# A change to a kernel

A Trainium2 kernel in raw Bass. Each change is traced through the code before it is run; then its result is given, and at the end why.

## The inputs

From the reference program:

~~~python
kernel_name = 'mk_rec_standalone_d1_rec_acb1f1'
_drawn_inputs = setup_inputs
def setup_inputs(seed: int = 0):
    np.random.seed(seed)
    _w = jnp.asarray
    def _rec_inputs():
        import jax
        import jax.numpy as jnp
        _rk = jax.random.key(seed)
        r_input_emb = -7.10856e-05 + 0.999911 * jax.random.normal(jax.random.fold_in(_rk, 1), (16384, 64, 64), jnp.float32)
        return r_input_emb
    r_input_emb = _rec_inputs()
    def _L0_rec_setup():
        import jax, jax.numpy as jnp
        import numpy as np
        EPS = 1e-08
        def _split_heads(x, H):
            B, F, E = x.shape
            return x.reshape(B, F, H, E // H).transpose(2, 0, 1, 3)
        key = jax.random.key(seed)
        ks = jax.random.split(key, 6)
        B, F, E = (16384, 64, 64)
        s = 1.0 / np.sqrt(E)
        return {'input_emb': jax.random.normal(ks[0], (B, F, E), jnp.float32), 'QW': jax.random.normal(ks[1], (E, E), jnp.float32) * s, 'Qb': jnp.zeros((E,), jnp.float32), 'KW': jax.random.normal(ks[2], (E, E), jnp.float32) * s, 'Kb': jnp.zeros((E,), jnp.float32), 'VW': jax.random.normal(ks[3], (E, E), jnp.float32) * s, 'Vb': jnp.zeros((E,), jnp.float32), 'RW': jax.random.normal(ks[4], (E, E), jnp.float32) * s, 'Rb': jnp.zeros((E,), jnp.float32), 'gamma': jnp.ones((E,), jnp.float32), 'beta': jnp.zeros((E,), jnp.float32), 'num_head': 2}
    _L0_rec_all = _L0_rec_setup()
    _L0_rec_in = {k: v for k, v in _L0_rec_all.items() if k in ('QW', 'Qb', 'KW', 'Kb', 'VW', 'Vb', 'RW', 'Rb', 'gamma', 'beta', )}
    del _L0_rec_all
    return {
        "r_input_emb": r_input_emb,
        "L0_rec_QW": _L0_rec_in["QW"],
        "L0_rec_Qb": _L0_rec_in["Qb"],
        "L0_rec_KW": _L0_rec_in["KW"],
        "L0_rec_Kb": _L0_rec_in["Kb"],
        "L0_rec_VW": _L0_rec_in["VW"],
        "L0_rec_Vb": _L0_rec_in["Vb"],
        "L0_rec_RW": _L0_rec_in["RW"],
        "L0_rec_Rb": _L0_rec_in["Rb"],
        "L0_rec_gamma": _L0_rec_in["gamma"],
        "L0_rec_beta": _L0_rec_in["beta"],
    }
def setup_inputs(seed=0):
    import zlib
    import numpy as np
    out = dict(_drawn_inputs(seed))
    spreads = {'L0_rec_Qb': (0.0, 0.8),
     'L0_rec_Kb': (0.0, 0.8),
     'L0_rec_Vb': (0.0, 0.1),
     'L0_rec_Rb': (0.0, 0.1),
     'L0_rec_gamma': (1.0, 0.2),
     'L0_rec_beta': (0.0, 0.1)}
    factors = {}
    for name, (base, spread) in spreads.items():
        noise = np.random.default_rng([zlib.crc32(name.encode()), seed]).standard_normal(out[name].shape)
        drawn = base * np.exp(spread * noise) if base else spread * noise
        out[name] = jnp.asarray(drawn.astype(out[name].dtype))
    for name, factor in factors.items():
        out[name] = (out[name] * factor).astype(out[name].dtype)
    return out
~~~

## The kernel

This version passes the check below. Lines that stand in the diff are not repeated here, as marked.

~~~python
from contextlib import ExitStack
import concourse.bass as bass
from concourse import mybir
ALU = mybir.AluOpType
ACT = mybir.ActivationFunctionType
AX_X = mybir.AxisListType.X
BF16 = mybir.dt.bfloat16
F32 = mybir.dt.float32
P = 128
F = 64
E = 64
# ... lines 12 to 22 stand in the diff
    n_batch, _, _ = x.shape
    n_chunks = n_batch * F // CHUNK
# ... lines 25 to 104 stand in the diff
        attn_ready = sem("attn_ready")
        recip_done = sem("recip_done")
        attn_normed = sem("attn_normed")
        y_added = sem("y_added")
        stats_done = sem("stats_done")
        moments_done = sem("moments_done")
        var_eps_done = sem("var_eps_done")
        rstd_done = sem("rstd_done")
        centred_done = sem("centred_done")
        normed_done = sem("normed_done")
# ... lines 115 to 146 stand in the diff
            load(2, 0)
            sp.wait_ge(xt_ready, 2)
            load(3, 1)
            with sp.Fori(0, n_chunks // 2 - 2) as pair:
                c = 2 * pair
                for k in range(2):
                    sp.wait_ge(xt_ready, c + k + 3)
                    load(c + k + 4, k)
                    store(c + k, k)
# ... lines 156 to 193 stand in the diff
                                   eps_all[:, :].unsqueeze(2), ALU.add).then_inc(var_eps_done, 1)
                pool.wait_ge(var_eps_done, c + 1)
                pool.tensor_tensor(rstd[:, :], var_eps[:, :], minus_half[:, :], ALU.pow).then_inc(rstd_done, 1)
                pool.tensor_tensor(centred[:, :, :], y[slot][:, :, :], mean, ALU.subtract).then_inc(centred_done, 1)
                pool.wait_ge(centred_done, c + 1)
                pool.wait_ge(rstd_done, c + 1)
                pool.tensor_tensor(normed[:, :, :], centred[:, :, :],
                                   rstd[:, :].unsqueeze(2).to_broadcast(whole),
                                   ALU.mult).then_inc(normed_done, 1)
                pool.wait_ge(normed_done, c + 1)
                pool.tensor_tensor(scaled[:, :, :], normed[:, :, :],
                                   gamma_all[:, :].unsqueeze(1).to_broadcast(whole),
                                   ALU.mult).then_inc(scaled_done, 1)
# ... lines 207 to 213 stand in the diff
                add_beta(c, c)
# ... lines 215 to 221 stand in the diff
            act.wait_ge(const_made, 2)
# ... lines 223 to 228 stand in the diff
                    last = nc.scalar.activation(
                        q_t[:, :, h, :], front[1 - par][:, :].rearrange("k (n q) -> k n q", n=NB), ACT.Relu,
                        bias=q_bias_masked[:, h:h + 1], scale=head_mask[:, h:h + 1])
# ... lines 232 to 273 stand in the diff
                step(2 * pair + 2, 0)
# ... lines 275 to 470 stand in the diff
            step(0, 0, "first")
            step(1, 1, "early")
            step(2, 0, "middle")
            with pe.Fori(1, n_chunks // 2 - 1) as pair:
# ... lines 475 to 482 stand in the diff
    import numpy as _np
    import concourse.bacc as _bacc
    from concourse import mybir as _mybir
    from concourse.bass_utils import run_bass_kernel_spmd as _run
    nc = _bacc.Bacc("TRN2", target_bir_lowering=False, num_devices=1)
    arrays, args = {}, []
    for name in _INS:
        a = _np.ascontiguousarray(inputs[name])
        arrays[f"in_{name}_dram"] = a
        args.append(nc.dram_tensor(f"in_{name}_dram", a.shape, _mybir.dt.from_np(a.dtype), kind="ExternalInput").ap())
    out = nc.dram_tensor("out_0_dram", arrays["in_r_input_emb_dram"].shape, _mybir.dt.float32, kind="ExternalOutput").ap()
    rec_attention(nc, *args, out)
    r = _run(nc, [arrays], core_ids=[0])
    return r.results[0]["out_0_dram"]
~~~

## The check

Each version is built for the chip and then run in the instruction-level simulator with its race detector on. The run must end, and the outputs must be finite and agree with the reference within bounds. A version can fail by a data race, a semaphore race, a deadlock, NaN or inf, wrong values, a read of memory that it has not written, or a refusal by the build. The simulator fills memory that was never written with NaN and refuses most reads of bytes that still belong to an earlier tile.

## Change 1, to the kernel above

~~~diff
--- before.py
+++ after.py
@@ -12,11 +12,13 @@
 H = 2
 DH = E // H
 G = 2
-T = 4
-GT = G * T
-COLS = T * P
+NB = 8
+COLS = NB * F
 CHUNK = G * COLS
-NB = COLS // F
+T = COLS // P
+U = 2
+NU = NB // U
+VR = 2 * E
 VW = DH + 1
 EPS = 1e-08
 def rec_attention(nc, x, qw, qb, kw, kb, vw, vb, rw, rb, gamma, beta, out):
@@ -25,80 +27,70 @@
     assert n_chunks * CHUNK == n_batch * F and n_chunks % 2 == 0 and n_chunks >= 4
     scale = float(DH) ** -0.5
     x_view = x.rearrange("b f e -> (b f) e").rearrange("(c g t p) e -> c g p t e", g=G, t=T, p=P)
-    out_view = out.rearrange("b f e -> (b f) e").rearrange("(c n p) e -> c p n e", n=GT, p=P)
+    out_view = out.rearrange("b f e -> (b f) e").rearrange("(c g n q) e -> c g q n e", g=G, n=NB, q=F)
     with ExitStack() as ctx:
         def sb(name, shape, dt=F32):
             return ctx.enter_context(nc.sbuf_tensor(name, shape, dt))
-        def bank(name, dt=F32):
-            return ctx.enter_context(nc.psum_tensor(name, [P, 512 if dt == F32 else 1024], dt))
+        def bank(name):
+            return ctx.enter_context(nc.psum_tensor(name, [P, 512], F32))
         def sem(name):
             return ctx.enter_context(nc.semaphore(name))
         ident = sb("ident", [P, P])
-        ident_bf = sb("ident_bf", [P, P], BF16)
         wq = sb("wq", [P, P])
         wk = sb("wk", [P, P])
-        wvr = sb("wvr", [P, G, 2 * E])
+        wvr = sb("wvr", [P, VR])
         head_mask = sb("head_mask", [P, H])
         q_bias = sb("q_bias", [P, 1])
         q_bias_masked = sb("q_bias_masked", [P, H])
         k_bias = sb("k_bias", [P, 1])
-        vr_bias_in = sb("vr_bias_in", [1, 2 * E])
-        vr_bias_f32 = sb("vr_bias_f32", [1, 4, 2 * E])
-        vr_bias_rest = sb("vr_bias_rest", [1, 2, 4 * 2 * E])
-        vr_bias_part = sb("vr_bias_part", [1, 2, 4 * 2 * E], BF16)
-        vr_bias = sb("vr_bias", [P, 4 * 2 * E], BF16)
-        bias_rows = sb("bias_rows", [P, P], BF16)
-        max_select = sb("max_select", [P, COLS], BF16)
-        eps_all = sb("eps_all", [P, GT])
-        minus_half = sb("minus_half", [P, GT])
+        vr_bias = sb("vr_bias", [P, VR])
+        eps_all = sb("eps_all", [P, NB])
+        minus_half = sb("minus_half", [P, NB])
         gamma_all = sb("gamma_all", [P, E])
         beta_all = sb("beta_all", [P, E])
         x_in = [sb(f"x_in{i}", [P, T, G, E]) for i in range(2)]
         xt = sb("xt", [P, COLS])
+        xt_split = sb("xt_split", [P, NB, G, F])
         q_t = sb("q_t", [P, NB, H, F])
-        k_t = sb("k_t", [P, COLS])
-        vr = [sb(f"vr{i}", [P, T, G, 4, VW]) for i in range(2)]
-        row_max = [sb(f"row_max{g}", [P, NB]) for g in range(G)]
-        neg_max = [sb(f"neg_max{g}", [P, 2 * NB], BF16) for g in range(G)]
-        neg_max_t = [sb(f"neg_max_t{g}", [P, P], BF16) for g in range(G)]
-        probs = [sb(f"probs{g}", [P, COLS]) for g in range(G)]
-        probs_t = [sb(f"probs_t{g}", [P, COLS]) for g in range(G)]
-        recip = [sb(f"recip{g}", [P, T, H]) for g in range(G)]
-        attn = [sb(f"attn{g}", [P, T, E]) for g in range(G)]
-        y = [sb(f"y{i}", [P, GT, E]) for i in range(2)]
-        stats = sb("stats", [P, GT, 6])
-        moments = [sb(f"moments{i}", [P, GT, 2]) for i in range(2)]
-        var_eps = sb("var_eps", [P, GT])
-        rstd = sb("rstd", [P, GT])
-        centred = sb("centred", [P, GT, E])
-        normed = sb("normed", [P, GT, E])
-        scaled = sb("scaled", [P, GT, E])
-        y_out = [sb(f"y_out{i}", [P, GT, E]) for i in range(2)]
+        k_t = sb("k_t", [P, NB, G, F])
+        vr_raw = [sb(f"vr_raw{u}", [P, NU, VR]) for u in range(U)]
+        vr = [sb(f"vr{i}", [P, NB, 4, VW]) for i in range(2)]
+        row_max = [sb(f"row_max{u}", [P, NU * G]) for u in range(U)]
+        shifted = [sb(f"shifted{u}", [P, NU * G, F]) for u in range(U)]
+        probs = [sb(f"probs{u}", [P, NU, P]) for u in range(U)]
+        probs_t = [sb(f"probs_t{u}", [P, NU, H, F]) for u in range(U)]
+        recip = [sb(f"recip{u}", [P, NU, H]) for u in range(U)]
+        attn = [sb(f"attn{u}", [P, NU, E]) for u in range(U)]
+        y = [sb(f"y{i}", [P, NB, E]) for i in range(2)]
+        stats = sb("stats", [P, NB, 6])
+        moments = [sb(f"moments{i}", [P, NB, 2]) for i in range(2)]
+        var_eps = sb("var_eps", [P, NB])
+        rstd = sb("rstd", [P, NB])
+        centred = sb("centred", [P, NB, E])
+        normed = sb("normed", [P, NB, E])
+        scaled = sb("scaled", [P, NB, E])
+        y_out = [sb(f"y_out{i}", [P, NB, E]) for i in range(2)]
         front = [bank(f"front{i}") for i in range(2)]
-        score = [bank(f"score{g}") for g in range(G)]
-        turned = [bank(f"turned{g}") for g in range(G)]
-        turned_bf = [t[:, :].bitcast(BF16) for t in turned]
-        attn_ps = [bank(f"attn_ps{g}") for g in range(G)]
+        score = [bank(f"score{u}") for u in range(U)]
+        turned = [bank(f"turned{u}") for u in range(U)]
+        attn_ps = [bank(f"attn_ps{u}") for u in range(U)]
+        const_zeroed = sem("const_zeroed")
         const_loaded = sem("const_loaded")
-        const_zeroed = sem("const_zeroed")
         const_made = sem("const_made")
-        bias_step = sem("bias_step")
         x_loaded = [sem(f"x_loaded{i}") for i in range(2)]
         xt_ready = sem("xt_ready")
         xt_copied = sem("xt_copied")
+        xt_split_copied = sem("xt_split_copied")
         q_ready = sem("q_ready")
         q_copied = sem("q_copied")
         k_ready = sem("k_ready")
         k_copied = sem("k_copied")
         vr_ready = sem("vr_ready")
+        vr_biased = sem("vr_biased")
         vr_copied = sem("vr_copied")
         scores_ready = sem("scores_ready")
         max_found = sem("max_found")
-        max_high = sem("max_high")
-        max_split = sem("max_split")
-        max_turned = sem("max_turned")
-        max_t_copied = sem("max_t_copied")
-        shifted_ready = sem("shifted_ready")
+        shift_done = sem("shift_done")
         exp_done = sem("exp_done")
         probs_turned = sem("probs_turned")
         probs_t_copied = sem("probs_t_copied")
@@ -115,32 +107,30 @@
         scaled_done = sem("scaled_done")
         result_done = sem("result_done")
         stored = [sem(f"stored{i}") for i in range(2)]
-        N_CONST_DMAS = 6 * G + 4
+        N_CONST_DMAS = 8 * G + 2
         block = ctx.enter_context(nc.Block())
         @block.sync
         def _(sp):
             sp.wait_ge(const_zeroed, 1)
-            n = 0
             for g in range(G):
                 r = slice(g * E, (g + 1) * E)
                 for dst, src in (
-                    (wq[r, r], qw), (wk[r, r], kw), (wvr[r, g, 0:E], vw), (wvr[r, g, E:2 * E], rw),
+                    (wq[r, r], qw), (wk[r, r], kw), (wvr[r, 0:E], vw), (wvr[r, E:VR], rw),
                     (q_bias[r, :], qb.rearrange("(e o) -> e o", o=1)),
                     (k_bias[r, :], kb.rearrange("(e o) -> e o", o=1)),
+                    (vr_bias[r, 0:E], vb.partition_broadcast(E)),
+                    (vr_bias[r, E:VR], rb.partition_broadcast(E)),
                 ):
                     sp.dma_start(dst, src).then_inc(const_loaded, 16)
-                    n += 1
-            sp.dma_start(vr_bias_in[:, 0:E], vb.rearrange("(o e) -> o e", o=1)).then_inc(const_loaded, 16)
-            sp.dma_start(vr_bias_in[:, E:2 * E], rb.rearrange("(o e) -> o e", o=1)).then_inc(const_loaded, 16)
             sp.dma_start(gamma_all[:, :], gamma.partition_broadcast(P)).then_inc(const_loaded, 16)
             sp.dma_start(beta_all[:, :], beta.partition_broadcast(P)).then_inc(const_loaded, 16)
-            assert n + 4 == N_CONST_DMAS
             def load(c, slot):
                 for g in range(G):
                     sp.dma_start(x_in[slot][:, :, g, :], x_view[c, g]).then_inc(x_loaded[slot], 16)
             def store(c, slot):
                 sp.wait_ge(result_done, c + 1)
-                sp.dma_start(out_view[c], y_out[slot][:, :, :]).then_inc(stored[slot], 16)
+                for g in range(G):
+                    sp.dma_start(out_view[c, g], y_out[slot][g * F:(g + 1) * F, :, :]).then_inc(stored[slot], 16)
             load(0, 0)
             load(1, 1)
             sp.wait_ge(xt_ready, 1)
@@ -156,38 +146,29 @@
             for c in range(n_chunks - 4, n_chunks):
                 store(c, c % 2)
             for k in range(2):
-                sp.wait_ge(stored[k], 16 * (n_chunks // 2))
+                sp.wait_ge(stored[k], 32 * (n_chunks // 2))
         @block.gpsimd
         def _(pool):
-            for m in (wq, wk, wvr, ident, ident_bf, vr_bias, bias_rows, max_select, neg_max_t[0], neg_max_t[1]):
-                flat = m[:, :, :] if m is wvr else m[:, :]
-                last = nc.gpsimd.memset(flat, 0.0)
+            for m in (wq, wk, ident, xt_split, q_t, k_t):
+                last = nc.gpsimd.memset(m[:], 0.0)
             last.then_inc(const_zeroed, 1)
             pool.wait_ge(const_zeroed, 1)
-            for m in (ident, ident_bf):
-                nc.gpsimd.affine_select(out=m[:, :], in_=m[:, :], compare_op=ALU.not_equal, fill=1.0, base=0,
-                                        pattern=[[-1, P]], channel_multiplier=1)
-            sel = max_select[:, :].rearrange("p (j k) -> p j k", j=NB)
-            for part in range(2):
-                last = nc.gpsimd.affine_select(out=sel, in_=sel, compare_op=ALU.not_equal, fill=1.0,
-                                               base=-part * NB, pattern=[[-1, NB], [0, F]], channel_multiplier=1)
-                last.then_inc(const_zeroed, 1)
-                pool.wait_ge(const_zeroed, 2 + part)
-            for row in (0, 32, 64):
-                nc.gpsimd.memset(bias_rows[row:row + 1, :], 1.0)
-            for q in range(4):
+            nc.gpsimd.affine_select(out=ident[:, :], in_=ident[:, :], compare_op=ALU.not_equal, fill=1.0, base=0,
+                                    pattern=[[-1, P]], channel_multiplier=1).then_inc(const_zeroed, 1)
+            pool.wait_ge(const_zeroed, 2)
+            for q in range(P // DH):
                 for h in range(H):
                     last = nc.gpsimd.memset(head_mask[q * DH:(q + 1) * DH, h:h + 1], 1.0 if q % H == h else 0.0)
             last.then_inc(const_zeroed, 1)
-            pool.wait_ge(const_zeroed, 4)
+            pool.wait_ge(const_zeroed, 3)
             nc.gpsimd.memset(eps_all[:, :], EPS)
             nc.gpsimd.memset(minus_half[:, :], -0.5)
             for i in range(2):
-                last = nc.gpsimd.memset(vr[i][:, :, :, :, :], 1.0)
+                last = nc.gpsimd.memset(vr[i][:], 1.0)
             last.then_inc(const_made, 1)
-            pool.wait_ge(const_loaded, 16 * (N_CONST_DMAS))
+            pool.wait_ge(const_loaded, 16 * N_CONST_DMAS)
             def finish(c, slot):
-                whole = [P, GT, E]
+                whole = [P, NB, E]
                 mean = moments[slot][:, :, 0:1].to_broadcast(whole)
                 pool.wait_ge(moments_done, c + 1)
                 pool.tensor_tensor(var_eps[:, :].unsqueeze(2), moments[slot][:, :, 1:2],
@@ -207,7 +188,7 @@
                 pool.wait_ge(scaled_done, c + 1)
             def add_beta(c, slot):
                 pool.tensor_tensor(y_out[slot][:, :, :], scaled[:, :, :],
-                                   beta_all[:, :].unsqueeze(1).to_broadcast([P, GT, E]),
+                                   beta_all[:, :].unsqueeze(1).to_broadcast([P, NB, E]),
                                    ALU.add).then_inc(result_done, 1)
             for c in range(2):
                 finish(c, c)
@@ -215,7 +196,7 @@
             with pool.Fori(1, n_chunks // 2) as pair:
                 for k in range(2):
                     finish(2 * pair + k, k)
-                    pool.wait_ge(stored[k], 16 * pair)
+                    pool.wait_ge(stored[k], 32 * pair)
                     add_beta(2 * pair + k, k)
         @block.scalar
         def _(act):
@@ -223,6 +204,11 @@
             def copy_xt(c, par):
                 act.wait_ge(xt_ready, c + 1)
                 nc.scalar.activation(xt[:, :], front[par][:, :], ACT.Copy).then_inc(xt_copied, 1)
+                for g in range(G):
+                    r = slice(g * E, (g + 1) * E)
+                    last = nc.scalar.activation(xt_split[r, :, g, :],
+                                                front[par][r, :].rearrange("k (n q) -> k n q", n=NB), ACT.Copy)
+                last.then_inc(xt_split_copied, 1)
             def relu_q(c, par):
                 act.wait_ge(q_ready, c + 1)
                 for h in range(H):
@@ -232,42 +218,49 @@
                 last.then_inc(q_copied, 1)
             def relu_k(c, par):
                 act.wait_ge(k_ready, c + 1)
-                nc.scalar.activation(k_t[:, :], front[par][:, :], ACT.Relu,
-                                     bias=k_bias[:, 0:1]).then_inc(k_copied, 1)
-            def relu_vr(c, u, par):
-                act.wait_ge(vr_ready, 2 * c + u + 1)
+                for g in range(G):
+                    r = slice(g * E, (g + 1) * E)
+                    last = nc.scalar.activation(k_t[r, :, g, :],
+                                                front[par][r, :].rearrange("k (n q) -> k n q", n=NB), ACT.Relu,
+                                                bias=k_bias[r, 0:1])
+                last.then_inc(k_copied, 1)
+            def relu_vr(c, u, par, fresh):
+                act.wait_ge(vr_biased, 2 * c + u + 1)
+                if not fresh:
+                    act.wait_ge(attn_ready, 2 * (c - 2) + u + 1)
+                    act.wait_ge(y_added, 2 * (c - 2) + u + 1)
                 nc.scalar.activation(
-                    vr[par][:, 2 * u:2 * u + 2, :, :, 0:DH],
-                    front[(par + 3 + u) % 2][:, :].rearrange("p (t g b d) -> p t g b d", t=2, g=G, b=4),
-                    ACT.Relu).then_inc(vr_copied, 1)
-            def exps(c, g):
-                act.wait_ge(shifted_ready, 2 * c + g + 1)
-                nc.scalar.activation(probs[g][:, :], score[g][:, :], ACT.Exp, scale=scale).then_inc(exp_done, 1)
-            def copy_probs_t(c, g):
-                act.wait_ge(probs_turned, 2 * c + g + 1)
-                nc.scalar.activation(probs_t[g][:, :], turned[g][:, :], ACT.Copy).then_inc(probs_t_copied, 1)
+                    vr[par][:, u * NU:(u + 1) * NU, :, 0:DH],
+                    vr_raw[u][:, :, :].rearrange("p n (b d) -> p n b d", b=4), ACT.Relu).then_inc(vr_copied, 1)
+            def exps(c, u):
+                act.wait_ge(shift_done, 2 * c + u + 1)
+                nc.scalar.activation(probs[u][:, :, :].rearrange("p n (g k) -> p (n g) k", g=G), shifted[u][:, :, :],
+                                     ACT.Exp, scale=scale).then_inc(exp_done, 1)
+            def copy_probs_t(c, u):
+                act.wait_ge(probs_turned, 2 * c + u + 1)
+                nc.scalar.activation(probs_t[u][:, :, :, :].rearrange("p n h q -> p (n h q)"), turned[u][:, :],
+                                     ACT.Copy).then_inc(probs_t_copied, 1)
             def step(c, par, first=False, last=False):
-                if not last:
-                    copy_xt(c + 1, 1 - par)
+                nxt = 1 - par
+                if not last:
+                    copy_xt(c + 1, nxt)
                 exps(c, 0)
                 if not last:
-                    relu_q(c + 1, 1 - par)
+                    relu_q(c + 1, nxt)
                 exps(c, 1)
+                if not last:
+                    relu_k(c + 1, nxt)
                 copy_probs_t(c, 0)
                 if not last:
-                    relu_k(c + 1, 1 - par)
+                    relu_vr(c + 1, 0, nxt, first)
                 copy_probs_t(c, 1)
                 if not last:
-                    if not first:
-                        act.wait_ge(attn_ready, 2 * c)
-                        act.wait_ge(y_added, 2 * c)
-                    relu_vr(c + 1, 0, 1 - par)
-                    relu_vr(c + 1, 1, 1 - par)
+                    relu_vr(c + 1, 1, nxt, first)
             copy_xt(0, 0)
             relu_q(0, 0)
             relu_k(0, 0)
-            relu_vr(0, 0, 0)
-            relu_vr(0, 1, 0)
+            relu_vr(0, 0, 0, True)
+            relu_vr(0, 1, 0, True)
             step(0, 0, first=True)
             with act.Fori(0, n_chunks // 2 - 1) as pair:
                 step(2 * pair + 1, 1)
@@ -275,196 +268,166 @@
             step(n_chunks - 1, 1, last=True)
         @block.vector
         def _(dve):
-            dve.wait_ge(const_loaded, 16 * (N_CONST_DMAS))
+            dve.wait_ge(const_loaded, 16 * N_CONST_DMAS)
             dve.wait_ge(const_made, 1)
-            nc.vector.tensor_scalar(q_bias_masked[:, :], head_mask[:, :], q_bias[:, 0:1], None, ALU.mult)
-            nc.vector.tensor_copy(vr_bias_f32[:, :, :],
-                                  vr_bias_in[:, :].unsqueeze(1).to_broadcast([1, 4, 2 * E])).then_inc(bias_step, 1)
-            dve.wait_ge(bias_step, 1)
-            flat = vr_bias_f32[:, :, :].rearrange("o n e -> o (n e)")
-            nc.vector.tensor_copy(vr_bias_part[:, 0, :], flat).then_inc(bias_step, 1)
-            dve.wait_ge(bias_step, 2)
-            nc.vector.tensor_tensor(vr_bias_rest[:, 0, :], flat, vr_bias_part[:, 0, :], ALU.subtract).then_inc(bias_step, 1)
-            dve.wait_ge(bias_step, 3)
-            nc.vector.tensor_copy(vr_bias_part[:, 1, :], vr_bias_rest[:, 0, :]).then_inc(bias_step, 1)
-            dve.wait_ge(bias_step, 4)
-            nc.vector.tensor_tensor(vr_bias_rest[:, 1, :], vr_bias_rest[:, 0, :], vr_bias_part[:, 1, :],
-                                    ALU.subtract).then_inc(bias_step, 1)
-            dve.wait_ge(bias_step, 5)
-            nc.vector.tensor_copy(vr_bias[0:1, :], vr_bias_part[:, 0, :])
-            nc.vector.tensor_copy(vr_bias[32:33, :], vr_bias_part[:, 1, :])
-            nc.vector.tensor_copy(vr_bias[64:65, :], vr_bias_rest[:, 1, :]).then_inc(const_made, 1)
-            def maxima(c, g):
-                n = 2 * c + g + 1
+            nc.vector.tensor_scalar(q_bias_masked[:, :], head_mask[:, :], q_bias[:, 0:1], None,
+                                    ALU.mult).then_inc(const_made, 1)
+            def shift(c, u):
+                n = 2 * c + u + 1
+                rows = score[u][:, :].rearrange("p (n k) -> p n k", n=NU * G)
                 dve.wait_ge(scores_ready, n)
-                nc.vector.tensor_reduce(row_max[g][:, :], score[g][:, :].rearrange("p (n k) -> p n k", n=NB),
-                                        AX_X, ALU.max).then_inc(max_found, 1)
+                nc.vector.tensor_reduce(row_max[u][:, :], rows, AX_X, ALU.max).then_inc(max_found, 1)
                 dve.wait_ge(max_found, n)
-                nc.vector.tensor_scalar(neg_max[g][:, 0:NB], row_max[g][:, :], -1.0, None,
-                                        ALU.mult).then_inc(max_high, 1)
-                dve.wait_ge(max_high, n)
-                nc.vector.scalar_tensor_tensor(out=neg_max[g][:, NB:2 * NB], in0=row_max[g][:, :], scalar=-1.0,
-                                               in1=neg_max[g][:, 0:NB], op0=ALU.mult,
-                                               op1=ALU.subtract).then_inc(max_split, 1)
-            def copy_max_t(c, g):
-                dve.wait_ge(max_turned, 2 * c + g + 1)
-                nc.vector.tensor_copy(neg_max_t[g][0:2 * NB, :],
-                                      turned_bf[g][0:2 * NB, 0:P]).then_inc(max_t_copied, 1)
-            def combine(c, g, par):
-                n = 2 * c + g + 1
-                acc = attn_ps[g][:, 0:T * H * VW].rearrange("p (t h d) -> p t h d", t=T, h=H)
+                nc.vector.tensor_tensor(shifted[u][:, :, :], rows,
+                                        row_max[u][:, :].unsqueeze(2).to_broadcast([P, NU * G, F]),
+                                        ALU.subtract).then_inc(shift_done, 1)
+            def bias_vr(c, u, par):
+                dve.wait_ge(vr_ready, 2 * c + u + 1)
+                nc.vector.tensor_tensor(
+                    vr_raw[u][:, :, :], front[(1 - par + u) % 2][:, :].rearrange("p (n e) -> p n e", n=NU),
+                    vr_bias[:, :].unsqueeze(1).to_broadcast([P, NU, VR]), ALU.add).then_inc(vr_biased, 1)
+            def combine(c, u, par):
+                n = 2 * c + u + 1
+                acc = attn_ps[u][:, 0:NU * H * VW].rearrange("p (n d) -> p n d", n=NU * H)
                 dve.wait_ge(attn_ready, n)
-                nc.vector.reciprocal(recip[g][:, :, :], acc[:, :, :, DH:VW].rearrange("p t h o -> p t (h o)")
-                                     ).then_inc(recip_done, 1)
+                nc.vector.reciprocal(recip[u][:, :, :].rearrange("p n h -> p (n h)").unsqueeze(2),
+                                     acc[:, :, DH:VW]).then_inc(recip_done, 1)
                 dve.wait_ge(recip_done, n)
                 nc.vector.scalar_tensor_tensor(
-                    out=attn[g][:, :, :].rearrange("p t (h d) -> p (t h) d", h=H),
-                    in0=acc[:, :, :, 0:DH].rearrange("p t h d -> p (t h) d"), scalar=0.0,
-                    in1=recip[g][:, :, :].rearrange("p t h -> p (t h)").unsqueeze(2).to_broadcast([P, T * H, DH]),
+                    out=attn[u][:, :, :].rearrange("p n (h d) -> p (n h) d", h=H), in0=acc[:, :, 0:DH], scalar=0.0,
+                    in1=recip[u][:, :, :].rearrange("p n h -> p (n h)").unsqueeze(2).to_broadcast([P, NU * H, DH]),
                     op0=ALU.max, op1=ALU.mult).then_inc(attn_normed, 1)
                 dve.wait_ge(attn_normed, n)
                 nc.vector.tensor_tensor(
-                    y[par][:, g * T:(g + 1) * T, :].rearrange("p t (b d) -> p t b d", b=2),
-                    attn[g][:, :, :].rearrange("p t (b d) -> p t b d", b=2),
-                    vr[par][:, :, g, 2:4, 0:DH], ALU.add).then_inc(y_added, 1)
-            def moments_of(c, par, g):
-                dve.wait_ge(y_added, 2 * c + g + 1)
-                for n in range(g * T, (g + 1) * T):
+                    y[par][:, u * NU:(u + 1) * NU, :].rearrange("p n (b d) -> p n b d", b=2),
+                    attn[u][:, :, :].rearrange("p n (b d) -> p n b d", b=2),
+                    vr[par][:, u * NU:(u + 1) * NU, 2:4, 0:DH], ALU.add).then_inc(y_added, 1)
+            def moments_of(c, u, par):
+                dve.wait_ge(y_added, 2 * c + u + 1)
+                for n in range(u * NU, (u + 1) * NU):
                     last = nc.vector.bn_stats(stats[:, n, :], y[par][:, n, :])
                 last.then_inc(stats_done, 1)
             def finish_moments(c, par):
                 dve.wait_ge(stats_done, 2 * c + 2)
                 dve.nop(nofuse=True)
-                for n in range(GT):
+                for n in range(NB):
                     last = nc.vector.bn_aggr(moments[par][:, n, :], stats[:, n, :])
                 last.then_inc(moments_done, 1)
-            def post(c, par, y_used=None):
-                if y_used is not None:
-                    dve.wait_ge(scaled_done, y_used)
-                combine(c, 0, par)
-                moments_of(c, par, 0)
-            def post2(c, par):
-                combine(c, 1, par)
-                moments_of(c, par, 1)
-                finish_moments(c, par)
             def step(c, par, kind):
-                maxima(c, 0)
-                maxima(c, 1)
-                copy_max_t(c, 0)
-                if kind == "first":
-                    copy_max_t(c, 1)
-                    return
-                post(c - 1, 1 - par, None if kind == "early" else c - 2)
-                copy_max_t(c, 1)
-                post2(c - 1, 1 - par)
+                shift(c, 0)
+                shift(c, 1)
+                if kind != "first":
+                    if kind == "middle":
+                        dve.wait_ge(centred_done, c - 2)
+                    combine(c - 1, 0, 1 - par)
+                    moments_of(c - 1, 0, 1 - par)
+                if kind != "last":
+                    bias_vr(c + 1, 0, 1 - par)
+                if kind != "first":
+                    combine(c - 1, 1, 1 - par)
+                if kind != "last":
+                    bias_vr(c + 1, 1, 1 - par)
+                if kind != "first":
+                    moments_of(c - 1, 1, 1 - par)
+                    finish_moments(c - 1, 1 - par)
+            for u in range(U):
+                bias_vr(0, u, 0)
             step(0, 0, "first")
             step(1, 1, "early")
             step(2, 0, "early")
             with dve.Fori(1, n_chunks // 2 - 1) as pair:
                 step(2 * pair + 1, 1, "middle")
                 step(2 * pair + 2, 0, "middle")
-            step(n_chunks - 1, 1, "middle")
-            post(n_chunks - 1, 1, n_chunks - 2)
-            post2(n_chunks - 1, 1)
+            dve.wait_ge(centred_done, n_chunks - 3)
+            step(n_chunks - 1, 1, "last")
+            dve.wait_ge(centred_done, n_chunks - 2)
+            for u in range(U):
+                combine(n_chunks - 1, u, 1)
+                moments_of(n_chunks - 1, u, 1)
+            finish_moments(n_chunks - 1, 1)
         @block.tensor
         def _(pe):
-            pe.wait_ge(const_loaded, 16 * (N_CONST_DMAS))
+            pe.wait_ge(const_loaded, 16 * N_CONST_DMAS)
             pe.wait_ge(const_made, 2)
-            def turn_x(c, par, xn, prev):
-                pe.wait_ge(x_loaded[par], xn)
-                if prev is not None:
-                    pe.wait_ge(vr_copied, prev - 1)
+            def turn_x(c, par, loads, fresh):
+                pe.wait_ge(x_loaded[par], loads)
+                if not fresh:
+                    pe.wait_ge(vr_biased, 2 * c - 1)
                 for t in range(T):
                     last = nc.tensor.transpose(front[par][:, t * P:(t + 1) * P],
                                                x_in[par][:, t, :, :].rearrange("p g e -> p (g e)"), ident[:, :])
                 last.then_inc(xt_ready, 1)
-            def project_q(c, par, prev):
+            def project_q(c, par, fresh):
                 pe.wait_ge(xt_copied, c + 1)
-                if prev is not None:
-                    pe.wait_ge(vr_copied, prev)
+                if not fresh:
+                    pe.wait_ge(vr_biased, 2 * c)
                 nc.tensor.matmul(front[1 - par][:, :], wq[:, :], xt[:, :], start=True, stop=True).then_inc(q_ready, 1)
             def project_k(c, par):
+                pe.wait_ge(xt_split_copied, c + 1)
                 nc.tensor.matmul(front[par][:, :], wk[:, :], xt[:, :], start=True, stop=True).then_inc(k_ready, 1)
             def project_vr(c, u, par):
                 pe.wait_ge(q_copied if u == 0 else k_copied, c + 1)
-                b = front[(par + 3 + u) % 2]
-                nc.tensor.matmul(b[:, :], bias_rows[:, :], vr_bias[:, :], start=True, stop=False,
-                                 skip_group_check=True)
-                for i in range(2):
-                    t = 2 * u + i
-                    last = nc.tensor.matmul(b[:, i * 256:(i + 1) * 256], xt[:, t * P:(t + 1) * P],
-                                            wvr[:, :, :].rearrange("p g e -> p (g e)"), start=False, stop=(i == 1),
-                                            skip_group_check=True)
+                b = front[(1 - par + u) % 2]
+                for n in range(NU):
+                    last = nc.tensor.matmul(b[:, n * VR:(n + 1) * VR],
+                                            xt_split[:, u * NU + n, :, :].rearrange("k g q -> k (g q)"),
+                                            wvr[:, :], start=True, stop=True)
                 last.then_inc(vr_ready, 1)
-            def scores(c, g, first):
-                r = slice(g * E, (g + 1) * E)
+            def scores(c, u, first):
                 if not first:
-                    pe.wait_ge(exp_done, 2 * (c - 1) + g + 1)
-                for n in range(NB):
-                    last = nc.tensor.matmul(score[g][:, n * F:(n + 1) * F],
-                                            q_t[r, n, :, :].rearrange("k h q -> k (h q)"),
-                                            k_t[r, n * F:(n + 1) * F], start=(n == 0), stop=False,
-                                            skip_group_check=True)
+                    pe.wait_ge(shift_done, 2 * (c - 1) + u + 1)
+                for n in range(NU):
+                    last = nc.tensor.matmul(score[u][:, n * P:(n + 1) * P],
+                                            q_t[:, u * NU + n, :, :].rearrange("k h q -> k (h q)"),
+                                            k_t[:, u * NU + n, :, :].rearrange("k g q -> k (g q)"),
+                                            start=True, stop=True)
                 last.then_inc(scores_ready, 1)
-            def turn_max(c, g, first):
-                pe.wait_ge(max_split, 2 * c + g + 1)
+            def turn_probs(c, u, first):
+                pe.wait_ge(exp_done, 2 * c + u + 1)
                 if not first:
-                    pe.wait_ge(probs_t_copied, 2 * (c - 1) + g + 1)
-                nc.tensor.transpose(turned_bf[g][0:2 * NB, 0:P], neg_max[g][:, :], ident_bf[:, :]
-                                    ).then_inc(max_turned, 1)
-            def shift(c, g):
-                pe.wait_ge(max_t_copied, 2 * c + g + 1)
-                nc.tensor.matmul(score[g][:, :], neg_max_t[g][:, :], max_select[:, :], start=False, stop=True,
-                                 skip_group_check=True).then_inc(shifted_ready, 1)
-            def turn_probs(c, g):
-                pe.wait_ge(exp_done, 2 * c + g + 1)
-                for t in range(T):
-                    last = nc.tensor.transpose(turned[g][:, t * P:(t + 1) * P], probs[g][:, t * P:(t + 1) * P],
-                                               ident[:, :])
+                    pe.wait_ge(probs_t_copied, 2 * (c - 1) + u + 1)
+                for n in range(NU):
+                    last = nc.tensor.transpose(turned[u][:, n * P:(n + 1) * P], probs[u][:, n, :], ident[:, :])
                 last.then_inc(probs_turned, 1)
-            def attend(c, g, par, early):
-                pe.wait_ge(probs_t_copied, 2 * c + g + 1)
-                pe.wait_ge(vr_copied, 2 * c + 2)
+            def attend(c, u, par, early):
+                pe.wait_ge(probs_t_copied, 2 * c + u + 1)
+                pe.wait_ge(vr_copied, 2 * c + u + 1)
                 if not early:
-                    pe.wait_ge(attn_normed, 2 * (c - 1) + g + 1)
+                    pe.wait_ge(attn_normed, 2 * (c - 1) + u + 1)
                 pe.nop(nofuse=True)
-                for t in range(T):
+                for n in range(NU):
                     for h in range(H):
-                        for b in range(2):
-                            r = slice(b * F, (b + 1) * F)
-                            col = (t * H + h) * VW
-                            last = nc.tensor.matmul(
-                                attn_ps[g][r, col:col + VW], probs_t[g][r, t * P + h * F:t * P + (h + 1) * F],
-                                vr[par][r, t, g, h, :], start=True, stop=True)
+                        for g in range(G):
+                            r = slice(g * F, (g + 1) * F)
+                            col = (n * H + h) * VW
+                            last = nc.tensor.matmul(attn_ps[u][r, col:col + VW], probs_t[u][r, n, h, :],
+                                                    vr[par][r, u * NU + n, h, :], start=True, stop=True)
                 last.then_inc(attn_ready, 1)
             def step(c, par, kind):
-                first, last = kind == "first", kind == "last"
+                first, last, early = kind == "first", kind == "last", kind == "early"
                 nxt = 1 - par
                 pe.wait_ge(q_copied, c + 1)
                 pe.wait_ge(k_copied, c + 1)
-                for g in range(G):
-                    scores(c, g, first)
-                if not last:
-                    turn_x(c + 1, nxt, 16 * (c + 1 - nxt) + 32, 2 * (c + 1))
-                turn_max(c, 0, first)
+                scores(c, 0, first)
+                if not last:
+                    turn_x(c + 1, nxt, 16 * (c + 1 - nxt) + 32, False)
+                scores(c, 1, first)
+                if not last:
+                    project_q(c + 1, nxt, False)
                 if not first:
-                    attend(c - 1, 0, nxt, kind == "early")
-                shift(c, 0)
-                turn_max(c, 1, first)
-                if not last:
-                    project_q(c + 1, nxt, 2 * (c + 1))
-                shift(c, 1)
+                    attend(c - 1, 0, nxt, early)
+                if not last:
+                    project_k(c + 1, nxt)
+                turn_probs(c, 0, first)
+                if not last:
+                    project_vr(c + 1, 0, nxt)
                 if not first:
-                    attend(c - 1, 1, nxt, kind == "early")
-                turn_probs(c, 0)
-                if not last:
-                    project_k(c + 1, nxt)
-                turn_probs(c, 1)
-                if not last:
-                    project_vr(c + 1, 0, nxt)
+                    attend(c - 1, 1, nxt, early)
+                turn_probs(c, 1, first)
+                if not last:
                     project_vr(c + 1, 1, nxt)
-            turn_x(0, 0, 32, None)
-            project_q(0, 0, None)
+            turn_x(0, 0, 32, True)
+            project_q(0, 0, True)
             project_k(0, 0)
             project_vr(0, 0, 0)
             project_vr(0, 1, 0)
@@ -475,8 +438,8 @@
                 step(2 * pair + 1, 1, "middle")
                 step(2 * pair + 2, 0, "middle")
             step(n_chunks - 1, 1, "last")
-            attend(n_chunks - 1, 0, 1, False)
-            attend(n_chunks - 1, 1, 1, False)
+            for u in range(U):
+                attend(n_chunks - 1, u, 1, False)
 _INS = ["r_input_emb", "L0_rec_QW", "L0_rec_Qb", "L0_rec_KW", "L0_rec_Kb", "L0_rec_VW", "L0_rec_Vb", "L0_rec_RW",
         "L0_rec_Rb", "L0_rec_gamma", "L0_rec_beta"]
 def kernel(**inputs):
~~~

### Trace

1. Hunks in order.
- Constants: `NB=8`, `COLS=512`, `CHUNK=1024`, `T=4`, `NU=4`, `VR=128`; `n_chunks=1024`.
- Allocations: new `xt_split`, `vr_raw`, `shifted`; `k_t` 4-D, `wvr` and `vr_bias` `[P,128]`; `out_view` per `g`; the same 8 PSUM banks; new semaphores `xt_split_copied`, `vr_biased`, `shift_done`.
- Sync: 18 constant DMAs; two stores per chunk; `stored` counts by 32.
- Pool: a new memset list; `const_zeroed` counts to 3.
- Scalar: split copies, split `relu_k`, `relu_vr` from `vr_raw`, `exps` from `shifted`.
- Vector: `shift`, `bias_vr`, a new step order, `centred_done` waits.
- Tensor: new `project_vr`, `scores`, `turn_probs`, `attend` layouts and waits; bias and max matmuls removed.

2. Constants. The DMA count is 2×8+2=18=`N_CONST_DMAS`. `wvr` left the memset list, but `wvr[r,0:E]` and `wvr[r,E:VR]` for both `g` cover all 128×128 elements; `vr_bias` likewise. `wq`, `wk`, `xt_split`, `q_t`, `k_t` are zeroed before `const_zeroed`=1. `const_made` gets 1 from Pool and 1 from `q_bias_masked`, which meets the waits for 2. `stored[k]` ends at 32×512, the final wait; `32 * pair` guards `y_out[k]` against the stores of chunk c−2.

3. Values. `front[par]` holds rows (g,e), columns (n,q). `xt_split` and `k_t` are block-diagonal in g, off-diagonal zero.
- `project_vr`: out rows (g,q), 128 columns of V|R; four slices fill 512 columns.
- `scores`: lhsT columns (h,q), K=128 over (g,e); rhs block (g,k) is nonzero only on rows of g. The output rows are (h,q), columns (g,k). Eight groups of 64 per bank match `NU * G`.
- The transpose of `probs[u][:, n, :]` gives rows (g,k), columns (h,q), the layout of `probs_t`.
- `attend`: rows `r`, `vr[..., h, :]` with the ones column at `DH`; 8×33=264 columns.
- Output rows (g,q), batch n, match `out_view[c, g]`.
Every matmul is `start=True, stop=True` on its own columns; the Trainium skill page "PSUM — Partial Sum Buffer" states that the first flag clears bits, not data, so earlier slices survive. Each Vector op has one PSUM tensor input, and the partition starts 0 and 64 agree between input, output and bias.

4. `front` banks, chunk d with parity p. The uses are xT in `front[p]`, Q in `front[1-p]`, K in `front[p]`, VR u=0 in `front[1-p]`, VR u=1 in `front[p]`.
- `turn_x(d+1)` writes `front[1-p]` after `vr_biased >= 2(d+1)-1`, which is `bias_vr(d,0)`.
- `project_q(d+1)` writes `front[p]` after `vr_biased >= 2d+2`.
- `project_k` waits `xt_split_copied`; `project_vr` waits `q_copied` or `k_copied`.
Each overwrite has its reader's semaphore ahead of it.

5. `xt` and `xt_split` overwrite. `copy_xt(d+1)` follows `xt_ready >= d+2`, whose transposes follow `vr_biased >= 2d+1` and come after `project_vr(d,1)` in matmul order. `q_t` and `k_t` are rewritten after `q_ready`/`k_ready` of c+1, which follow `scores(c,1)`.

6. `score[u]` is rewritten after `shift_done >= 2(c-1)+u+1`, its last reader. `row_max[u]` is rewritten after `scores_ready`, which chains from that same `shift_done`.

7. `shifted[u]`: written by `shift(c,u)`, read by `exps(c,u)`. Does `shift(c+1,u)` wait for `exps(c,u)`? Its waits are `scores_ready` and `max_found`. `scores(c+1,u)` follows `turn_probs(c,0)` and `turn_probs(c,1)` on the tensor queue, which wait `exp_done >= 2c+u+1`. The chain holds.

8. `probs[u]`: `exps(c+1,u)` waits `shift_done`, from `scores_ready`, from matmuls issued after the transposes of `turn_probs(c,u)`; the Trainium skill page "TensorE: Matmul & The Clock Gate" states that matmuls end in program order. `probs_t[u]`: `copy_probs_t(c,u)` follows `probs_turned`, and `attend(c-1,u)` precedes `turn_probs(c,u)`. `turned[u]` has the `probs_t_copied` wait.

9. `vr_raw[u]` is a single buffer: `bias_vr(d,u)` writes, `relu_vr(d,u)` reads. Is `bias_vr(d+1,u)` ordered after `relu_vr(d,u)`? It waits `vr_ready` from `project_vr(d+1,u)` in tensor step d.
- For d≥1, u=0: `project_vr(d+1,0)` waits `q_copied >= d+2`. `relu_q(d+1)` is issued on Scalar after `relu_vr(d,0)` and `relu_vr(d,1)`; no `vr_copied` wait of chunk d lies on this path, since `attend(d-1,u)` waits only `vr_copied >= 2(d-1)+u+1`.
- The order therefore rests on a read by an earlier Scalar instruction being over when a later Scalar instruction increments `q_copied`. The PSUM page gives Scalar a strict FIFO queue, and increments fire on completion. So the read is finished by the time of that increment on an in-order engine. The same holds for d=0.
This closes on engine order, not on a dedicated semaphore.

10. `vr[par]` halves: `relu_vr(d,u)` waits `attn_ready` and `y_added >= 2(d-2)+u+1`, the readers of that half. d=0 and d=1 are fresh; d=2 waits 1 and 2. `combine(c,u)` reads `vr` after `attn_ready`, which follows `vr_copied`.

11. `y[par]`: `combine(k)` needs `centred` of k−2, value k−1. In step c, k=c−1 and the wait is c−2, correct; step 3 waits 1. Step 2 writes `y[1]` for the first time. The last step waits `n_chunks-3`, the tail `n_chunks-2`. `centred` is the only Pool reader of `y` and, with `var_eps` before it, the last reader of `moments[slot]`; `var_eps_done` is waited before `centred` issues. So `finish_moments(k)` is covered. `stats` for chunk k is rewritten after the `bn_aggr` of k−1 on Vector, with semaphore-waited ops between.

12. Deadlock check, middle step c.
- Tensor `scores(c,0)` needs `shift(c-1,0)`; `turn_x(c+1)` needs `bias_vr(c,0)` of Vector step c−1; `project_q(c+1)` needs `bias_vr(c,1)`.
- `attend(c-1,0)` needs `copy_probs_t(c-1,0)`, `relu_vr(c-1,0)` and `combine(c-2,0)`, all from earlier steps.
- `project_k` needs `copy_xt(c+1)`; `turn_probs(c,0)` needs `exps(c,0)`, from `shift(c,0)`.
- Vector `combine(c-1,0)` needs that attend; `bias_vr(c+1,0)` needs `relu_q(c+1)`; `combine(c-1,1)` needs `attend(c-1,1)`, which needs `copy_probs_t(c-1,1)` from Scalar step c−1.
- Scalar `relu_vr(c+1,0)` needs `bias_vr(c+1,0)` and `combine(c-1,0)`, both before it on Vector. `copy_probs_t(c,1)` needs `turn_probs(c,1)`, after `attend(c-1,1)`. `relu_vr(c+1,1)` needs `project_vr(c+1,1)` and `combine(c-1,1)`.
No wait points forward in a cycle. In step 1 ("early") `attend(0,u)` skips `attn_normed`, with no earlier reader of `attn_ps`.

13. `attend` and PSUM tiles. The two `g` matmuls use rows 0–63 and 64–127 and write the same bank, in quadrants 0–1 and 2–3. The PSUM page quotes a rule that different row tiles cannot use one bank at once, while the measured collision is per bank and quadrant; these quadrants differ, and the slicing `r` keeps its earlier form. `bias_vr` reads `front` on Vector while Scalar reads the other bank: `bias_vr(d,0)` reads `front[1-p]` while `relu_k(d)` reads `front[p]`; `bias_vr(d,1)` follows `k_copied`, and `copy_xt(d+1)` reads `front[1-p]` after `vr_biased`.

14. Space: new buffers are 2–4 KiB per partition each, far below the limit. The memset of `q_t` and `k_t` on Pool reaches Scalar through `const_made`.

15. Weighing. No fault certain on any schedule was found. The riskiest new access is the rewrite of `vr_raw[u]` by `bias_vr`, closed by `pe.wait_ge(q_copied if u == 0 else k_copied, c + 1)` together with Scalar's in-order execution. Remaining risk lies in how the race detector treats that order and in builder acceptance of the sliced 4-D operands. The forecast is a pass.

Verdict before the run: it passes the check (chance of passing: 72 in 100).

### Result

The version passed the check.

## Why change 1 passed

A near version failed with a data race:

~~~text
RaceCondition: Serialization hazard (Pool instruction with Q7 core 2 writing SBUF partitions 32-47 then Pool instruction with Q7 core 0 writing SBUF partitions 32-47): the earlier instruction is Pool instruction #12 and engine Pool is only synchronized with Pool instructions through #10 when the current instruction issues; two Q7 cores both reading, or both writing, the same 16 SBUF partitions at the same time can corrupt data and hang the Pool engine (seen on trn2 hardware). Make the Pool engine wait for the earlier instruction's completion before it issues the current one.
Earlier instruction:
[cut]
~~~

From that version to this one:

~~~diff
--- before.py
+++ after.py
@@ -155,10 +155,11 @@
             pool.wait_ge(const_zeroed, 1)
             nc.gpsimd.affine_select(out=ident[:, :], in_=ident[:, :], compare_op=ALU.not_equal, fill=1.0, base=0,
-                                    pattern=[[-1, P]], channel_multiplier=1)
+                                    pattern=[[-1, P]], channel_multiplier=1).then_inc(const_zeroed, 1)
+            pool.wait_ge(const_zeroed, 2)
             for q in range(P // DH):
                 for h in range(H):
                     last = nc.gpsimd.memset(head_mask[q * DH:(q + 1) * DH, h:h + 1], 1.0 if q % H == h else 0.0)
             last.then_inc(const_zeroed, 1)
-            pool.wait_ge(const_zeroed, 2)
+            pool.wait_ge(const_zeroed, 3)
             nc.gpsimd.memset(eps_all[:, :], EPS)
             nc.gpsimd.memset(minus_half[:, :], -0.5)
~~~

The most fragile place is the rewritten Pool set-up: the `affine_select` on `ident` writes all 128 partitions, and the `head_mask` memsets follow on slices `q * DH:(q + 1) * DH`, starting at 0, 32, 64, 96. Q7 cores count from the operand's start partition, so the memset starting at 32 writes partitions 32-47 with core 0, while a full-height instruction writes them with core 2.

The rule comes from the message: two Q7 cores must not both write, or both read, the same 16 partitions at once, even in different tensors. The Trainium skill page "GPSIMD Engine Reference" adds that consecutive Pool instructions are no barrier between cores.

The near version lacked the increment and the wait. Its message has Pool synchronized only through #10 and names #12 as the earlier instruction. The instruction text is cut, but the cores identify the pair: the `affine_select` is the only instruction ahead of the `head_mask` memsets that writes partitions 32-47 with core 2 and has no wait between it and them, and the later one is a `head_mask` memset starting at partition 32. Here `.then_inc(const_zeroed, 1)` with `pool.wait_ge(const_zeroed, 2)` separates them, and `pool.wait_ge(const_zeroed, 3)` separates those memsets from the full-height `eps_all` memset. The earlier kernel had `pool.wait_ge(const_zeroed, 2 + part)` before its sliced memsets; the change removed that loop.

The pass is a simulator result; the chip was not run.

The trace in hindsight. The forecast was right, but the trace never examined the Pool core hazard: step 1 notes "`const_zeroed` counts to 3", step 2 checks only value 1, and step 15 names `vr_raw` as riskiest. Steps 4 to 12 carried the forecast.

Step 9 stands: the wait in `attend(d-1,u)` reaches only `vr_copied >= 2(d-1)+u+1`, so the rewrite of `vr_raw[u]` rests on `q_copied` or `k_copied` and on Scalar's order; the run accepted that order.

Step 3 overstates twice. "On its own columns" is false for `attend`, whose two `g` matmuls share `col:col + VW` and differ in partitions, as step 13 says. "One PSUM tensor input" should read at most one, since the add into `y[par]` has none.

Step 14's route through `const_made` uses the printed `act.wait_ge(const_made, 2)`. The pass settles the detector and builder doubts, not the chip.

To carry over: when a change removes or rewrites Pool set-up code, list the waits that go with it, and check that a completion wait or an explicit drain on Pool stands between a full-height instruction and one on a slice with another start partition when both write, or both read, the same 16 partitions, even in a different tensor.
